# A change to a kernel

A Trainium2 kernel in raw Bass for eight cores. Each change is traced through the code before it is run; then its result is given, and at the end why.

## The inputs

From the reference program:

~~~python
kernel_name = 'mk_early_fusion_d2_tok_img768_r4_0912c6'
~~~

The reference program's inputs, by name, type and shape, before any split over the cores:

~~~text
x: float32 [32, 3, 64, 64]
txt: float32 [32, 77, 192]
L0_tok_W: float32 [192, 768]
L0_tok_b: float32 [192]
L0_attn_qkv_weight: float32 [576, 192]
L0_attn_qkv_bias: float32 [576]
L0_attn_proj_weight: float32 [192, 192]
L0_attn_proj_bias: float32 [192]
L0_ffn_gate_w: float32 [8, 192]
L0_ffn_shared_gate: float32 [2, 768, 192]
L0_ffn_shared_up: float32 [2, 768, 192]
L0_ffn_shared_down: float32 [2, 192, 768]
L0_ffn_routed_gate: float32 [8, 768, 192]
L0_ffn_routed_up: float32 [8, 768, 192]
L0_ffn_routed_down: float32 [8, 192, 768]
L1_attn_W_in: float32 [192, 1548]
L1_attn_conv_w: float32 [4, 1548]
L1_attn_theta_raw: float32 [1, 1, 12, 64, 1]
L1_attn_w_int_raw: float32 [1, 1, 6, 2, 64, 1]
L1_attn_decay_slopes: float32 [12]
L1_attn_score_scale: float32 [12]
L1_attn_score_bias: float32 [12]
L1_attn_phase_scale: float32 [12]
L1_attn_gated_norm_weight: float32 [1536]
L1_attn_W_readout: float32 [12, 128, 384]
L1_attn_W_gate: float32 [192, 1536]
L1_attn_W_out: float32 [2304, 192]
L1_ffn_ln1_g: float32 [192]
L1_ffn_ln1_b: float32 [192]
L1_ffn_qkv_w: float32 [576, 192]
L1_ffn_proj_w: float32 [192, 192]
L1_ffn_proj_b: float32 [192]
L1_ffn_ln2_g: float32 [192]
L1_ffn_ln2_b: float32 [192]
L1_ffn_gate_w: float32 [8, 192]
L1_ffn_gate_b: float32 [8]
L1_ffn_w1: float32 [8, 768, 192]
L1_ffn_b1: float32 [8, 768]
L1_ffn_w2: float32 [8, 192, 768]
L1_ffn_b2: float32 [8, 192]
~~~

## The kernel

This version passes the check below. Parts that the changes do not touch are left out, as marked.

~~~python
from contextlib import ExitStack, contextmanager
import numpy as np
import concourse.bass as bass
from concourse import mybir
F32 = mybir.dt.float32
BF16 = mybir.dt.bfloat16
I32 = mybir.dt.int32
ALU = mybir.AluOpType
ACT = mybir.ActivationFunctionType
X = mybir.AxisListType.X
NCORES = 8
BALL, NP_, NTXT, D = 32, 16, 77, 192
B = BALL // NCORES
L = NP_ + NTXT
T = B * L
TP = 124
TPG = 3
SPG = 4
GT = TP * TPG
G = T // GT
NTILE = T // TP
# ... lines 22 to 24 left out
HID, NE = 768, 8
IC = HID // 128
assert GT == SPG * L and G * GT == T and G == 1
class Core:
    def __init__(self, nc, ctx):
# ... lines 30 to 32 left out
        self.H = self.sb(ctx, "H", [TP, NTILE * D])
# ... lines 34 to 42 left out
        self.PS = ctx.enter_context(nc.psum_tensor("PS", [128, 8, 512], F32))
    def sb(self, ctx, name, shape, dt=F32):
        return ctx.enter_context(self.nc.sbuf_tensor(name, shape, dt))
# ... lines 46 to 58 left out
TTP = BALL * NTXT // NTT
# ... lines 60 to 67 left out
def embed(k, a, loads, mw):
    nc = k.nc
    KC = KP // 128
    with k.phase() as ctx:
# ... lines 72 to 97 left out
        with nc.Block() as block:
            @block.sync
            def _(sp):
# ... lines 101 to 108 left out
                for q in range(B):
                    for row, p, t, n in rows_of(q * L + NP_, NTXT):
                        sp.dma_start(k.H[p:p + n, t * D:(t + 1) * D], a["txt"][q, row:row + n, :]).then_inc(joined, 16)
                sp.wait_ge(ev, 1)
                for q in range(B):
                    for row, p, t, n in rows_of(q * L, NP_):
                        sp.dma_start(k.H[p:p + n, t * D:(t + 1) * D], tok[q * NP_ + row:q * NP_ + row + n, NTT, :]).then_inc(joined, 16)
# ... lines 116 to 123 left out
            def _(v):
# ... lines 125 to 131 left out
                for g, (tiles, p) in enumerate(groups):
                    cols = slice(tiles[0], tiles[-1] + 1)
# ... lines 134 to 147 left out
                    for x in tiles:
                        v.tensor_scalar(tok[0:p, x, :], tok[0:p, x, :], mv[0:p, x, 0:1], rs[0:p, x:x + 1],
                                        ALU.subtract, ALU.mult).then_inc(normed, 1)
# ... lines 151 to 157 left out
            def _(pe):
# ... lines 159 to 165 left out
                for q, (_, p) in enumerate(groups):
                    pe.wait_ge(am_ready, q + 1)
                    pe.transpose(k.PS[:, 4, q * TTP:q * TTP + p], am[0:p, q, 0:128], k.ident[0:p, 0:p])
                    ins = pe.transpose(k.PS[0:D1, 5, q * TTP:q * TTP + p], am[0:p, q, 128:D], k.ident[0:p, 0:p])
                ins.then_inc(turned, 1)
            @block.scalar
            def _(act):
                setup_scalar(act)
                def root(g):
                    tiles, p = groups[g]
                    cols = slice(tiles[0], tiles[-1] + 1)
# ... lines 177 to 181 left out
                for m in range(NPT):
                    act.wait_ge(mm, m + 1)
                    act.activation(tok[:, NTT + m, :], k.PS[:, m, 0:D], ACT.Copy).then_inc(ev, 1)
# ... lines 185 to 187 left out
def layernorm(k, tag, src, keep=None, gain=None, loads=None, add=None):
    nc = k.nc
    with k.phase() as ctx:
        st = k.sb(ctx, tag + "st", [TP, NTILE * 6])
        mv = k.sb(ctx, tag + "mv", [TP, NTILE * 2])
        sd = k.sb(ctx, tag + "sd", [TP, NTILE])
        rs = k.sb(ctx, tag + "rs", [TP, NTILE])
        xt = k.sb(ctx, tag + "xt", [TP, NTILE, D])
# ... lines 196 to 204 left out
        with nc.Block() as block:
# ... lines 206 to 213 left out
            if add:
                @block.gpsimd
                def _(po):
                    po.tensor_tensor(add[0][:, :], add[0][:, :], add[1][:, :], ALU.add)
            @block.vector
            def _(v):
                for t in range(NTILE):
                    v.bn_stats(st[:, t * 6:(t + 1) * 6], src[:, t * D:(t + 1) * D]).then_inc(stats, 1)
                v.wait_ge(stats, NTILE)
                for t in range(NTILE):
# ... lines 224 to 227 left out
                for t in range(NTILE):
                    dst = xt[:, t, :] if keep is None else keep[:, t * D:(t + 1) * D]
                    v.tensor_scalar(dst, src[:, t * D:(t + 1) * D], mv[:, t * 2:t * 2 + 1],
                                    rs[:, t:t + 1], ALU.subtract, ALU.mult).then_inc(xt_ready, 1)
            @block.tensor
            def _(pe):
                if keep is not None:
                    return
                for j in range(NTILE):
                    pe.wait_ge(xt_ready, j + 1)
                    pe.transpose(k.PS[:, 0, j * TP:(j + 1) * TP], xt[:, j, 0:128], k.ident[0:TP, 0:TP])
                    ins = pe.transpose(k.PS[0:D1, 1, j * TP:(j + 1) * TP], xt[:, j, 128:D], k.ident[0:TP, 0:TP])
                ins.then_inc(turned, 1)
            @block.scalar
            def _(act):
                act.wait_ge(aggr, NTILE)
# ... lines 244 to 250 left out
                for c, (dst, n) in enumerate(((k.x0, 128), (k.x1, D1))):
                    dst = dst[0:n, :]
                    if gain:
                        act.activation(dst, k.PS[0:n, c, 0:GT], ACT.Identity,
                                       scale=gb[0:n, 2 * c:2 * c + 1], bias=gb[0:n, 2 * c + 1:2 * c + 2])
                    else:
                        act.activation(dst, k.PS[0:n, c, 0:GT], ACT.Copy)
class AttentionWeights:
    def __init__(self, k, ctx, tag, w, proj):
        cols = w.shape[1]
        self.w0 = k.sb(ctx, tag + "w0", [128, cols])
        self.w1 = k.sb(ctx, tag + "w1", [128, cols])
        self.p0 = k.sb(ctx, tag + "p0", [128, D])
        self.p1 = k.sb(ctx, tag + "p1", [128, D])
        self.loads = [(self.w0[:, :], w[0:128, :]), (self.w1[:, :], w[128:256, :]), (self.p0[:, :], proj[0:128, :]),
                      (self.p1[:, :], proj[128:256, :])]
        self.w_in = nc_sem(k, tag + "w_in")
# ... lines 268 to 274 stand in the diff
    WQK = 2 * NC * 128
    WC = WQK + D
    VA = HD + 1
    RING = 4
    with k.phase() as ctx:
        w0, w1, p0, p1 = aw.w0, aw.w1, aw.p0, aw.p1
        kbd, vo = k.kbd, k.vo
        qT = k.sb(ctx, tag + "qT", [128, NC, GT])
        P = k.sb(ctx, tag + "P", [L, RING, 4, L])
        PT = k.sb(ctx, tag + "PT", [L, RING, 4, L])
        mx = k.sb(ctx, tag + "mx", [L, RING, 4])
        rz = k.sb(ctx, tag + "rz", [L, 2, HEADS])
        o = k.sb(ctx, tag + "o", [L, 2, HEADS, HD])
        oT0 = k.sb(ctx, tag + "oT0", [128, GT])
        oT1 = k.sb(ctx, tag + "oT1", [128, GT])
        sm = k.sb(ctx, tag + "sm", [128, 16])
        names = ("smooth_max", "smooth_ln", "smooth_sum", "smooth_exp", "smooth_cs", "smooth_inv", "smoothed",
# ... lines 292 to 295 left out
        SB, KB, TB, TO, OB = (0, 1, 2), (3, 4, 5), (4, 5), 3, (6, 7)
        def after(e, sem, count):
            if count > 0:
                e.wait_ge(s[sem], count)
        def ready(e):
            e.wait_ge(aw.w_in, 16 * len(aw.loads))
            if smooth:
                e.wait_ge(s["smoothed"], 4)
        def scores_of(n):
            return k.PS[0:L, SB[n % len(SB)], 0:4 * L].rearrange("p (j l) -> p j l", j=4)
        def values_of(u):
            return k.PS[0:L, OB[u // 2], (u % 2) * D:(u % 2 + 1) * D]
        def result_of(u):
            return k.PS[0:L, OB[u % 2], 0:HEADS * VA]
        with nc.Block() as block:
            @block.sync
            def _(sp):
                if sync_work:
                    sync_work(sp)
            @block.gpsimd
            def _(po):
                po.memset(oT1[D1:128, :], 0.0).then_inc(s["rows_set"], 1)
                po.wait_ge(s["rows_set"], 1)
# ... lines 319 to 324 stand in the diff
                if smooth:
                    v.wait_ge(aw.w_in, 16 * len(aw.loads))
                    for c, (ww, n) in enumerate(((w0, 128), (w1, D1))):
                        v.tensor_reduce(sm[0:n, 2 + c:3 + c], ww[0:n, :], X, ALU.max, apply_absolute_value=True).then_inc(s["smooth_max"], 1)
                    v.wait_ge(s["smooth_ln"], 4)
                    for c, n in enumerate((128, D1)):
                        v.tensor_scalar(sm[0:n, 6 + c:7 + c], sm[0:n, 6 + c:7 + c], -0.65, None, ALU.mult).then_inc(s["smooth_sum"], 1)
                    v.wait_ge(s["smooth_sum"], 2)
                    for c, n in enumerate((128, D1)):
                        v.scalar_tensor_tensor(sm[0:n, 8 + c:9 + c], sm[0:n, 4 + c:5 + c], 0.35, sm[0:n, 6 + c:7 + c],
                                               ALU.mult, ALU.add).then_inc(s["smooth_sum"], 1)
                    v.wait_ge(s["smooth_exp"], 2)
                    for c, n in enumerate((128, D1)):
                        v.tensor_scalar(sm[0:n, 10 + c:11 + c], sm[0:n, 10 + c:11 + c], 4.0 / 3.0, None, ALU.mult).then_inc(s["smooth_cs"], 1)
                    v.wait_ge(s["smooth_cs"], 2)
# ... lines 340 to 346 left out
                    for c, (xx, ww, n) in enumerate(((k.x0, w0, 128), (k.x1, w1, D1))):
                        v.tensor_scalar(ww[0:n, :], ww[0:n, :], sm[0:n, 12 + c:13 + c], None, ALU.mult).then_inc(s["smoothed"], 1)
                        v.tensor_scalar(xx[0:n, :], xx[0:n, :], sm[0:n, 14 + c:15 + c], None, ALU.mult).then_inc(s["smoothed"], 1)
                ready(v)
                def keep_k(c):
                    v.wait_ge(s["k_mm"], c + 1)
                    for j in (2, 3):
                        r = slice(32 * j, 32 * j + 32)
                        src = k.PS[r, KB[c], 0:GT].rearrange("p (s l) -> p s l", s=SPG)
                        ins = v.tensor_copy(kbd[r, c, :, j, :], src)
                    ins.then_inc(s["k_ev_v"], 1)
                def shift(n):
# ... lines 359 to 363 left out
                    v.tensor_tensor(P[:, h, :, :], scores_of(n), mx[:, h, :].unsqueeze(2).to_broadcast([L, 4, L]),
                                    ALU.subtract).then_inc(s["s_free"], 1)
                def keep_v(u):
                    v.wait_ge(s["v_mm"], 2 * (u // 2 + 1))
                    v.tensor_copy(vo[:, u, :, 0:HD], values_of(u).rearrange("p (h d) -> p h d", d=HD)).then_inc(s["v_ev"], 1)
                def normalise(u):
                    h = u % 2
                    v.wait_ge(s["o_mm"], NC * (u + 1))
                    oo = result_of(u).rearrange("p (h d) -> p h d", d=VA)
                    v.reciprocal(rz[:, h, :], oo[:, :, HD]).then_inc(s["rz_ready"], 1)
                    v.wait_ge(s["rz_ready"], u + 1)
                    after(v, "o_turned", u - 1)
                    v.tensor_tensor(o[:, h, :, :], oo[:, :, 0:HD], rz[:, h, :].unsqueeze(2).to_broadcast([L, HEADS, HD]),
                                    ALU.mult).then_inc(s["o_ready"], 1)
                for c in range(NC):
                    keep_k(c)
                for u in range(SPG):
                    keep_v(u)
                for n in range(NU):
# ... lines 383 to 390 stand in the diff
                    r = resid[:, j * D:(j + 1) * D]
                    v.tensor_tensor(r, k.PS[0:TP, SB[j], 0:D], r, ALU.add)
            @block.scalar
            def _(act):
                if smooth:
                    act.wait_ge(s["smooth_max"], 2)
                    for c, n in enumerate((128, D1)):
                        for q, src in ((0, k.gmax), (2, sm[:, 2:4])):
                            act.activation(sm[0:n, 4 + q + c:5 + q + c], src[0:n, c:c + 1], ACT.Ln).then_inc(s["smooth_ln"], 1)
                    act.wait_ge(s["smooth_sum"], 4)
                    for c, n in enumerate((128, D1)):
                        act.activation(sm[0:n, 10 + c:11 + c], sm[0:n, 8 + c:9 + c], ACT.Exp).then_inc(s["smooth_exp"], 1)
                ready(act)
                act.preload_act_table(ACT.Exp)
                def keep_q(c):
                    act.wait_ge(s["q_mm"], c + 1)
                    act.activation(qT[:, c, :], k.PS[:, SB[c], 0:GT], ACT.Copy).then_inc(s["q_ev"], 1)
                def keep_k(c):
                    act.wait_ge(s["k_mm"], c + 1)
                    for j in (0, 1):
                        r = slice(32 * j, 32 * j + 32)
                        src = k.PS[r, KB[c], 0:GT].rearrange("p (s l) -> p s l", s=SPG)
                        ins = act.activation(kbd[r, c, :, j, :], src, ACT.Copy)
                    ins.then_inc(s["k_ev_a"], 1)
# ... lines 415 to 418 left out
                def turned_p(n):
                    act.wait_ge(s["p_turned"], n + 1)
                    after(act, "o_mm", n - RING + 1)
                    act.activation(PT[:, n % RING, :, :], k.PS[0:L, TB[n % 2], 0:4 * L].rearrange("p (j l) -> p j l", j=4),
                                   ACT.Copy).then_inc(s["pt_ready"], 1)
                def turned_out(u):
                    act.wait_ge(s["o_turned"], u + 1)
                    act.activation(oT0[:, u * L:(u + 1) * L], k.PS[:, TO, 0:L], ACT.Copy)
                    act.activation(oT1[0:D1, u * L:(u + 1) * L], k.PS[0:D1, TO, L:2 * L], ACT.Copy).then_inc(s["ot_ready"], 1)
# ... lines 428 to 440 left out
            def _(pe):
                ready(pe)
                def q_or_k(half, c):
                    wc = slice((half * NC + c) * 128, (half * NC + c + 1) * 128)
                    y = k.PS[:, (SB, KB)[half][c], 0:GT]
                    pe.matmul(y, w0[:, wc], k.x0[:, :], start=True, stop=False)
                    pe.matmul(y, w1[:, wc], k.x1[:, :], start=False, stop=True).then_inc(s[("q_mm", "k_mm")[half]], 1)
                def values(u):
                    t = slice(u * L, (u + 1) * L)
# ... lines 450 to 460 left out
                def turn(n):
# ... lines 462 to 466 left out
                    for j in range(4):
                        ins = pe.transpose(k.PS[0:L, TB[n % 2], j * L:(j + 1) * L], P[:, n % RING, j, :], k.ident[0:L, 0:L])
                    ins.then_inc(s["p_turned"], 1)
                def weigh(n):
# ... lines 471 to 474 left out
                    for j in range(4):
                        hd = 4 * c + j
                        ins = pe.matmul(result_of(u)[:, hd * VA:(hd + 1) * VA], PT[:, n % RING, j, :], vo[:, u, hd, :],
                                        start=True, stop=True)
                    ins.then_inc(s["o_mm"], 1)
# ... lines 480 to 500 left out
                def project(j):
                    pe.wait_ge(s["ot_ready"], ((j + 1) * TP - 1) // L + 1)
                    t = slice(j * TP, (j + 1) * TP)
# ... lines 504 to 514 left out
SLOTS = 3
class ExpertBuffers:
    def __init__(self, k, ctx, tag, up, down, n_up, gate, gate_b=None):
# ... lines 518 to 521 left out
        self.f0 = k.sb(ctx, tag + "f0", [128, SLOTS, n_up])
        self.f1 = k.sb(ctx, tag + "f1", [128, SLOTS, n_up])
        self.fd = k.sb(ctx, tag + "fd", [128, SLOTS, IC * D])
        self.ul, self.rl = (k.sb(ctx, tag + n, [128, SLOTS, n_up], BF16) for n in ("ul", "rl"))
        self.dl = k.sb(ctx, tag + "dl", [128, SLOTS, IC * D], BF16)
        self.w_in = [nc_sem(k, tag + f"w_in{h}") for h in range(SLOTS)]
        self.up_low = nc_sem(k, tag + "up_low")
        self.down_low = nc_sem(k, tag + "down_low")
# ... lines 530 to 532 left out
        self.gbias = k.sb(ctx, tag + "gbias", [TP, NE])
        self.gate_in = nc_sem(k, tag + "gate_in")
        self.n_gate = 2 + (gate_b is not None)
    def load_gate(self, sp):
        sp.dma_start(self.g0[:, :], self.gate[0:128, :]).then_inc(self.gate_in, 16)
        sp.dma_start(self.g1[:, :], self.gate[128:D, :]).then_inc(self.gate_in, 16)
        if self.gate_b is not None:
            sp.dma_start(self.gbias[:, :], self.gate_b.to_broadcast([TP, NE])).then_inc(self.gate_in, 16)
    N_LOADS = 4
    def load(self, sp, e):
        h = e % SLOTS
        for dst, src in ((self.f0[:, h, :], self.up[e, 0:128, :]),
                         (self.f1[0:D1, h, :], self.up[e, 128:D, :]),
                         (self.f1[D1:2 * D1, h, :], self.up[e, 128:D, :]),
                         (self.fd[:, h, :].rearrange("p (c n) -> p c n", n=D),
                          self.down[e].rearrange("(c p) n -> p c n", p=128))):
# ... lines 549 to 567 stand in the diff
    def __init__(self, k, ctx, tag, cw, on_softmax, eb, b2=None, n_cols=NE):
        self.k, self.cw, self.on_softmax, self.eb, self.b2 = k, cw, on_softmax, eb, b2
        self.cwv = cw[:, :].rearrange("p (t e) -> p t e", e=n_cols)
        self.n_cols = n_cols
        self.lg, self.pr, self.key, self.cand, self.oh1, self.oh2, self.rank = (
            k.sb(ctx, tag + n, [TP, NTILE, NE]) for n in ("lg", "pr", "key", "cand", "oh1", "oh2", "rank"))
        self.r1 = k.sb(ctx, tag + "r1", [TP, 8, NTILE])
        self.l_mm = k.sem(ctx, tag + "l_mm")
        self.l_ready = k.sem(ctx, tag + "l_ready")
        self.shifted = k.sem(ctx, tag + "shifted")
        self.exp_ready = k.sem(ctx, tag + "exp_ready")
        self.step = k.sem(ctx, tag + "step")
        self.x_high = k.sem(ctx, tag + "x_high")
        self.x_low = k.sem(ctx, tag + "x_low")
        self.done = 0
        if b2 is not None:
            self.b2s = k.sb(ctx, tag + "b2s", [NTILE * NE, NTILE, D])
            self.cwT = k.sb(ctx, tag + "cwT", [NTILE * NE, TP])
# ... lines 586 to 590 left out
            self.b_added = k.sem(ctx, tag + "b_added")
    BANK = 7
    def over(self, n):
        return self.r1[:, n, :].unsqueeze(2).to_broadcast([TP, NTILE, NE])
# ... lines 595 to 597 left out
    def logits(self, pe):
        k, eb = self.k, self.eb
        pe.wait_ge(eb.gate_in, 16 * eb.n_gate)
        for t in range(NTILE):
            y = k.PS[0:TP, self.BANK, t * NE:(t + 1) * NE]
            c = slice(t * TP, (t + 1) * TP)
            pe.matmul(y, k.x0[:, c], eb.g0[:, :], start=True, stop=False)
            ins = pe.matmul(y, k.x1[0:D1, c], eb.g1[:, :], start=False, stop=True)
        ins.then_inc(self.l_mm, 1)
    def turn_weights(self, pe):
        pe.wait_ge(self.cw_ready, 1)
        pe.transpose(self.k.PS[0:NTILE * NE, self.BANK, 0:TP], self.cw[:, :],
                     self.k.ident[0:TP, 0:TP]).then_inc(self.cw_turned, 1)
    def biases(self, pe, t):
# ... lines 612 to 614 left out
        else:
            pe.wait_ge(self.b_added, t)
        pe.matmul(self.k.PS[0:TP, self.BANK, 0:D], self.cwT[:, :], self.b2s[:, t, :], start=True, stop=True).then_inc(self.b_mm, 1)
    def scalar(self, act):
        k, eb = self.k, self.eb
        act.activation(eb.xh[:, :], k.x0[:, :], ACT.Copy).then_inc(self.x_high, 1)
        act.activation(eb.xr[0:D1, :], k.x1[0:D1, :], ACT.Copy).then_inc(self.x_high, 1)
        act.preload_act_table(ACT.Exp)
        act.wait_ge(self.l_mm, 1)
        act.activation(self.lg[:, :, :], k.PS[0:TP, self.BANK, 0:NTILE * NE].rearrange("p (t e) -> p t e", e=NE),
                       ACT.Copy).then_inc(self.l_ready, 1)
        act.wait_ge(self.shifted, 1)
        act.activation(self.pr[:, :, :], self.pr[:, :, :], ACT.Exp).then_inc(self.exp_ready, 1)
    def turned_weights(self, act):
        act.wait_ge(self.cw_turned, 1)
        act.activation(self.cwT[:, :], self.k.PS[0:NTILE * NE, self.BANK, 0:TP], ACT.Copy).then_inc(self.cwT_ready, 1)
    def after(self, v, ins):
        self.done += 1
        ins.then_inc(self.step, 1)
        v.wait_ge(self.step, self.done)
    def shift(self, v):
        k, eb, lg = self.k, self.eb, self.lg
        for e in range(NE):
            ins = v.memset(self.rank[:, :, e], float(NE - e))
        self.after(v, ins)
# ... lines 640 to 642 left out
        v.tensor_tensor(eb.xl[:, :], k.x0[:, :], eb.xh[:, :], ALU.subtract).then_inc(self.x_low, 1)
        v.tensor_tensor(eb.xr[D1:2 * D1, :], k.x1[0:D1, :], eb.xr[0:D1, :], ALU.subtract).then_inc(self.x_low, 1)
        v.wait_ge(self.l_ready, 1)
        if eb.gate_b is not None:
            v.wait_ge(eb.gate_in, 16 * eb.n_gate)
            self.after(v, v.tensor_tensor(lg[:, :, :], lg[:, :, :], eb.gbias[:, :].unsqueeze(1).to_broadcast([TP, NTILE, NE]), ALU.add))
        self.after(v, v.tensor_reduce(self.r1[:, 0, :], lg[:, :, :], X, ALU.max))
        v.tensor_tensor(self.pr[:, :, :], lg[:, :, :], self.over(0), ALU.subtract).then_inc(self.shifted, 1)
    def normalise(self, v):
        v.wait_ge(self.exp_ready, 1)
        if self.on_softmax:
            self.after(v, v.tensor_reduce(self.r1[:, 1, :], self.pr[:, :, :], X, ALU.add))
            self.after(v, v.reciprocal(self.r1[:, 2, :], self.r1[:, 1, :]))
            self.after(v, v.tensor_tensor(self.pr[:, :, :], self.pr[:, :, :], self.over(2), ALU.mult))
    def best(self, v, n):
        cand, oh = self.cand, (self.oh1, self.oh2)[n]
        src = self.pr if self.on_softmax else self.lg
        if n == 1:
            self.after(v, v.scalar_tensor_tensor(self.key[:, :, :], self.oh1[:, :, :], -1e30, src[:, :, :], ALU.mult, ALU.add))
# ... lines 662 to 664 left out
        self.after(v, v.tensor_tensor(cand[:, :, :], cand[:, :, :], self.rank[:, :, :], ALU.mult))
        self.after(v, v.tensor_reduce(self.r1[:, 4, :], cand[:, :, :], X, ALU.max))
        self.after(v, v.tensor_tensor(oh[:, :, :], cand[:, :, :], self.over(4), ALU.is_equal))
    def weights(self, v):
        pr, oh1, r1 = self.pr, self.oh1, self.r1
        self.after(v, v.tensor_tensor(oh1[:, :, :], oh1[:, :, :], self.oh2[:, :, :], ALU.add))
        self.after(v, v.tensor_tensor(pr[:, :, :], pr[:, :, :], oh1[:, :, :], ALU.mult))
        self.after(v, v.tensor_reduce(r1[:, 5, :], pr[:, :, :], X, ALU.add))
        if self.on_softmax:
            self.after(v, v.tensor_scalar(r1[:, 5, :], r1[:, 5, :], 1e-8, None, ALU.add))
        self.after(v, v.reciprocal(r1[:, 6, :], r1[:, 5, :]))
        self.after(v, v.tensor_tensor(self.cwv[:, :, 0:NE], pr[:, :, :], self.over(6), ALU.mult))
        if self.b2 is not None:
            v.sem_inc(self.cw_ready, 1)
    def add_biases(self, v, t):
        v.wait_ge(self.b_mm, t + 1)
        r = self.k.H[:, t * D:(t + 1) * D]
        v.tensor_tensor(r, self.k.PS[0:TP, self.BANK, 0:D], r, ALU.add).then_inc(self.b_added, 1)
def experts(k, tag, cw, n_exp, eb, gated, on_softmax, b1=None, b2=None, sync_more=None, pool_more=None):
    nc = k.nc
    NQ = 2 if gated else 1
# ... lines 686 to 698 stand in the diff
        up_mm = k.sem(ctx, tag + "up_mm")
        act_ready = k.sem(ctx, tag + "act_ready")
        hf_ready = k.sem(ctx, tag + "hf_ready")
        hi_ready = k.sem(ctx, tag + "hi_ready")
        lo_ready = k.sem(ctx, tag + "lo_ready")
        down_mm = k.sem(ctx, tag + "down_mm")
        y_added = k.sem(ctx, tag + "y_added")
        def after(e, sem, count):
            if count > 0:
                e.wait_ge(sem, count)
        with nc.Block() as block:
            @block.sync
            def _(sp):
                router.load(sp)
                if b1 is not None:
                    sp.dma_start(b1s[:, :], b1).then_inc(b1_in, 16)
                for e in range(SLOTS, n_exp):
                    sp.wait_ge(down_mm, (e - SLOTS + 1) * IC)
                    eb.load(sp, e)
                    if sync_more and 4 <= e < 8:
                        sync_more(sp, e - 4)
# ... lines 720 to 728 stand in the diff
                    n = e * IC + c
                    h = e % SLOTS
                    if n == 0:
                        pe.wait_ge(router.x_high, 2)
                        pe.wait_ge(router.x_low, 2)
# ... lines 734 to 744 stand in the diff
                        pe.matmul(y, rh, xr[:, :], start=False, stop=False)
                        ins = pe.matmul(y, rl[:, h, w], xr[:, :], start=False, stop=True)
                    ins.then_inc(up_mm, 1)
                def second(e, c):
                    n = e * IC + c
                    h = e % SLOTS
                    pe.wait_ge(lo_ready, n + 1)
                    if c == 0:
                        pe.wait_ge(eb.down_low, e + 1)
                    w = slice(c * D, (c + 1) * D)
# ... lines 755 to 766 stand in the diff
                for n, (e, c) in enumerate(steps):
                    first(e, c)
                    if b2 is not None and e == 1 and c < IC - 1:
                        if c == 0:
                            router.turn_weights(pe)
                        elif c >= 2:
                            router.biases(pe, c - 2)
                    if n >= LAG:
                        second(*steps[n - LAG])
                for e, c in steps[-LAG:]:
                    second(e, c)
            @block.scalar
            def _(act):
                router.scalar(act)
                if b1 is not None:
                    act.wait_ge(b1_in, 16)
                act.preload_act_table(ACT.Silu if gated else ACT.Gelu)
# ... lines 784 to 803 stand in the diff
                    v.wait_ge(down_mm, (e + 1) * IC)
                    if b2 is not None and e == 1:
# ... lines 806 to 812 stand in the diff
                    for c in range(IC):
# ... lines 814 to 823 stand in the diff
                                router.normalise(v)
                            elif c in (2, 3):
                                router.best(v, c - 2)
                            elif c == 4:
                                router.weights(v)
                        if b2 is not None and e == 1 and c >= IC - NTILE:
                            v.wait_ge(y_added, TPG)
# ... lines 831 to 839 stand in the diff
NQC = KQ // 2
NZ = 1 + NKC + 2 * NQC
KS = 4
EX = 3 * HH
MAXLEN = 1024
KV_AT = (1, 2, 3, 4, 5, 6)
Q_AT = ((7, 8), (9, 10), (11, 12))
assert len(KV_AT) == NKC == 6 and len(Q_AT) == NQC and NZ == 13
def heads_of(c):
    return 4 * (c // 2) + c % 2, 4 * (c // 2) + 2 + c % 2
PART = 32
class MixerWeights:
    def __init__(self, k, ctx, tag, a):
        sb = lambda n, shape: k.sb(ctx, tag + n, shape)
        self.wi0 = sb("wi0", [128, NZ * 128])
        self.wi1 = sb("wi1", [128, NZ * 128])
# ... lines 856 to 877 left out
        self.w_in = nc_sem(k, tag + "w_in")
# ... lines 879 to 883 left out
    def load_part(self, sp, part):
        for dst, src in (self.readout_loads, self.out_loads, self.in_loads, self.gate_loads)[part]:
            sp.dma_start(dst, src).then_inc(self.readout_in if part == 0 else self.w_in, 16)
    def scale(self, po):
        po.wait_ge(self.readout_in, 16 * len(self.readout_loads))
        po.tensor_copy(self.sel3[:, :, :].rearrange("p c n -> p (c n)"), self.sel[:, :])
        for hd in range(KH):
# ... lines 891 to 893 left out
            for a, b in val:
                po.tensor_scalar(self.wr[:, hd, a:b], self.wr[:, hd, a:b], self.nw[:, hd:hd + 1], 0.5, ALU.mult, ALU.mult)
            for a, b in gate:
                po.tensor_scalar(self.wr[:, hd, a:b], self.wr[:, hd, a:b], self.nw[:, hd:hd + 1], None, ALU.mult)
def mixer_setup(k, ctx, mw):
# ... lines 899 to 912 left out
    def vector(v):
        v.memset(mw.halfpi[:, :], float(np.pi / 2))
        v.wait_ge(s["par_a"], 3)
        v.tensor_scalar(par[:, 0, :], par[:, 0, :], -2.999, -0.001, ALU.mult, ALU.add).then_inc(s["par_v"], 1)
        v.tensor_scalar(par[:, 3, :], par[:, 1, :], 1e-6, None, ALU.add).then_inc(s["par_v"], 1)
        v.scalar_tensor_tensor(hp[:, 6:7], hp[:, 2:3], 0.0, hp[:, 5:6], ALU.max, ALU.add).then_inc(s["par_v"], 1)
        v.wait_ge(s["par_v"], 3)
        v.reciprocal(par[:, 3, :], par[:, 3, :]).then_inc(s["par_v"], 1)
        v.tensor_scalar(hp[:, 7:8], hp[:, 6:7], -1.0, None, ALU.mult).then_inc(s["tw_ready"], 1)
        v.wait_ge(s["par_v"], 4)
        v.scalar_tensor_tensor(par[:, 1, :], par[:, 1, :], float(HH) ** -0.5, par[:, 3, :], ALU.mult, ALU.mult).then_inc(s["par_v"], 1)
        v.wait_ge(s["par_v"], 5)
        v.tensor_tensor(par[:, 3, :], par[:, 0, :], par[:, 2, :], ALU.mult).then_inc(s["par_ready"], 1)
    return scalar, vector
def memory_mixer(k, tag, mw):
    nc = k.nc
    NWO = 3 * NKC
    with k.phase() as ctx:
# ... lines 931 to 945 left out
        sg = k.sb(ctx, tag + "sg", [128, 3, 2, GT])
# ... lines 947 to 955 left out
        def after(e, sem, count):
            if count > 0:
                e.wait_ge(s[sem], count)
        def loaded(e):
            e.wait_ge(mw.w_in, 16 * len(mw.loads))
        with nc.Block() as block:
            @block.tensor
            def _(pe):
                loaded(pe)
                def conv(m):
                    after(pe, "z_taken", m - len(CB) + 1)
                    wc = slice(m * 128, (m + 1) * 128)
# ... lines 968 to 980 left out
                def gate(c, i):
# ... lines 982 to 984 left out
                    wc = slice(hd * 128, (hd + 1) * 128)
# ... lines 986 to 1002 left out
                def out_product(c, q):
                    pe.wait_ge(s["y_ready"], 4 * c + (1, 3, 4)[q])
                    n = 3 * c + q
                    for j in range(TPG):
                        t = slice(j * TP, (j + 1) * TP)
                        y = y0[:, c % 2, q, t] if q < 2 else y1[:, c % 2, t]
                        ins = pe.matmul(out_tile(j), y, wo[:, n, :], start=(n == 0 and j != 1), stop=(n == NWO - 1 and j != 0))
                    ins.then_inc(s["wo_mm"], 1)
# ... lines 1011 to 1038 left out
            def _(act):
                loaded(act)
                def tap(m):
                    n = KH if m == 0 else 128
                    act.wait_ge(s["z_mm"], m + 1)
                    act.activation(z[0:n, m, :], k.PS[0:n, CB[m % len(CB)], 0:GT], ACT.Copy, scale=cwt[0:n, m, KS - 1:KS]).then_inc(s["tap_a"], 1)
                def silu(m):
                    n = KH if m == 0 else 128
                    act.wait_ge(s["z_taken"], m + 1)
                    act.activation(z[0:n, m, :], z[0:n, m, :], ACT.Silu).then_inc(s["z_ready" if m <= NKC else "q_ready"], 1)
# ... lines 1049 to 1058 left out
                def norm_scale(c):
                    after(act, "run_ready", c - 1)
                    act.wait_ge(s["i_mm"], c + 1)
                    act.activation(cc[:, c % 2, :], k.PS[:, BI, 0:GT], ACT.Copy, scale=par[:, 1, c:c + 1]).then_inc(s["cc_ready"], 1)
                def gate(c, i):
# ... lines 1064 to 1066 left out
                    act.activation(sg[:, c % 3, i, :], k.PS[:, GB[n % 2], 0:GT], ACT.Silu).then_inc(s["g_ready"], 1)
# ... lines 1068 to 1077 left out
                def rest_tanh(n):
                    act.wait_ge(s["ro_mm"], 3 * n + 3)
                    after(act, "y_ready", 2 * (n - 2) + 2)
                    gr, vr = (slice(64, 128), slice(0, 64)) if n % 2 == 0 else (slice(0, 64), slice(64, 128))
# ... lines 1082 to 1114 left out
                act.preload_act_table(ACT.Silu)
# ... lines 1116 to 1145 left out
            def _(v):
                loaded(v)
                def taps(m):
# ... lines 1149 to 1152 left out
                    for q in range(1, KS):
                        ins = v.scalar_tensor_tensor(zs[:, :, q:L], ps[:, :, 0:L - q], cwt[0:n, m, KS - 1 - q:KS - q], zs[:, :, q:L],
                                                     ALU.mult, ALU.add)
                        if q < KS - 1:
                            ins.then_inc(s["tap_v"], 1)
                            v.wait_ge(s["tap_v"], 2 * m + q)
                    ins.then_inc(s["z_taken"], 1)
                def weights():
                    v.wait_ge(s["sp_ready"], 1)
                    v.scalar_tensor_tensor(st[:, :], st[:, :], 0.0, sa[:, :], ALU.max, ALU.add).then_inc(s["sp_v"], 1)
                    v.wait_ge(s["sp_v"], 1)
                    v.tensor_tensor(st[:, :], st[:, :], tw[:, :], ALU.mult).then_inc(s["sp_v"], 1)
# ... lines 1165 to 1167 left out
                    v.tensor_tensor_scan(pd[:, :], mask[0:KH, :], pw[:, :], 0.0, ALU.mult, ALU.add).then_inc(s["id_v"], 1)
# ... lines 1169 to 1172 left out
                def split_sums():
                    rest = rn[PART:PART + KH, :]
                    high, mid, low = (parts[q * PART:q * PART + KH, 1, :] for q in range(3))
                    v.wait_ge(s["parts_set"], 1)
                    v.wait_ge(s["id_ready"], 1)
                    v.tensor_copy(high, pd[:, :]).then_inc(s["sum_parts_v"], 1)
                    v.wait_ge(s["sum_parts_v"], 1)
                    v.tensor_tensor(rest, pd[:, :], high, ALU.subtract).then_inc(s["sum_parts_v"], 1)
# ... lines 1181 to 1183 left out
                    v.tensor_tensor(low, rest, mid, ALU.subtract).then_inc(s["sum_parts_ready"], 1)
                def weighted(c):
                    after(v, "rot_ready", c - 1)
                    v.wait_ge(s["w_mm"], c + 1)
                    v.tensor_tensor(kvw[:, c % 2, :], z[:, KV_AT[c], :], k.PS[:, BW, 0:GT], ALU.mult).then_inc(s["kvw_ready"], 1)
                def phase(c):
# ... lines 1190 to 1192 left out
                    v.scalar_tensor_tensor(a, a, 1.0, r[:, c, :], ALU.add, ALU.mult).then_inc(s["newton"], 1)
                    v.wait_ge(s["newton"], c * 2 + 1)
                    v.scalar_tensor_tensor(a, a, 2.0, r[:, c, :], ALU.subtract, ALU.mult).then_inc(s["newton"], 1)
                    v.wait_ge(s["newton"], c * 2 + 2)
                    after(v, "rot_ready", c - 1)
                    v.scalar_tensor_tensor(cs[:, c % 2, 1, :], z[:, KV_AT[c], :], par[:, 3, c:c + 1], a, ALU.mult, ALU.mult).then_inc(s["phi_ready"], 1)
                def running(c):
                    p = c % 2
                    v.wait_ge(s["rot_ready"], c + 1)
                    for h in range(2):
                        v.tensor_tensor_scan(ri[:, p, h, :], mask[:, :], ri[:, p, h, :], 0.0, ALU.mult, ALU.add).then_inc(s["run_v"], 1)
                    v.wait_ge(s["cc_ready"], c + 1)
                    v.wait_ge(s["run_v"], c * 2 + 2)
                    v.tensor_tensor(ri[:, p, :, :], ri[:, p, :, :], cc[:, p, :].unsqueeze(1).to_broadcast([128, 2, GT]), ALU.mult).then_inc(s["run_ready"], 1)
                def match(c):
                    p = c % 2
                    v.wait_ge(s["prod_ready"], c + 1)
                    for i, hd in enumerate(heads_of(c)):
                        w = slice(64 * i, 64 * i + 64)
                        v.tensor_tensor(f[0:64, hd, :], ma[w, p, 0, :], mb[w, p, 1, :], ALU.add)
                        v.tensor_tensor(f[64:128, hd, :], ma[w, p, 1, :], mb[w, p, 0, :], ALU.subtract).then_inc(s["f_ready"], 1)
                def gated(c):
                    v.wait_ge(s["g_ready"], 2 * c + 2)
                    for i, hd in enumerate(heads_of(c)):
                        v.wait_ge(s["f_ready"], 2 * c + i + 1)
                        ins = v.tensor_tensor(f[:, hd, :], f[:, hd, :], sg[:, c % 3, i, :], ALU.mult)
                    ins.then_inc(s["h_ready"], 1)
                def values(n):
# ... lines 1221 to 1223 left out
                    v.scalar_tensor_tensor(y0[:, c % 2, i, :], t0[:, i, :], 1.0, k.PS[:, RO[(3 * n) % len(RO)], 0:GT], ALU.add, ALU.mult).then_inc(s["y_ready"], 1)
                def rest(n):
# ... lines 1226 to 1228 left out
                    vr = slice(0, 64) if i == 0 else slice(64, 128)
                    v.scalar_tensor_tensor(y1[vr, c % 2, :], t1[vr, :], 1.0, k.PS[vr, RO[(3 * n + 2) % len(RO)], 0:GT], ALU.add, ALU.mult).then_inc(s["y_ready"], 1)
# ... lines 1231 to 1235 left out
                for c in range(NKC):
# ... lines 1237 to 1243 left out
                    if c >= 2:
                        match(c - 2)
                        gated(c - 2)
                running(NKC - 1)
                for c in range(NKC - 2, NKC):
                    match(c)
                    gated(c)
# ... lines 1251 to 1256 left out
                for j in range(TPG):
                    h = k.H[:, j * D:(j + 1) * D]
                    v.tensor_tensor(h, out_tile(j), h, ALU.add)
            @block.gpsimd
            def _(po):
                loaded(po)
                po.memset(parts[:, :, :], 0.0).then_inc(s["parts_set"], 1)
                def split_weights():
                    rest = mb[PART:PART + KH, 0, 0, :]
                    high, mid, low = (parts[q * PART:q * PART + KH, 0, :] for q in range(3))
                    po.wait_ge(s["parts_set"], 1)
                    po.wait_ge(s["pw_ready"], 1)
                    po.tensor_copy(high, pw[:, :]).then_inc(s["parts_v"], 1)
                    po.wait_ge(s["parts_v"], 1)
                    po.tensor_tensor(rest, pw[:, :], high, ALU.subtract).then_inc(s["parts_v"], 1)
# ... lines 1272 to 1274 left out
                    po.tensor_tensor(low, rest, mid, ALU.subtract).then_inc(s["parts_ready"], 1)
                    po.wait_ge(s["parts_ready"], 1)
                def rotate(c):
# ... lines 1278 to 1281 left out
                    po.tensor_tensor(ri[:, p, :, :], cs[:, p, :, :], kvw[:, p, :].unsqueeze(1).to_broadcast([128, 2, GT]), ALU.mult).then_inc(s["rot_ready"], 1)
                def products(c):
# ... lines 1284 to 1288 left out
                    for m, q in ((ma, 0), (mb, 1)):
                        qq = z[:, Q_AT[c // 2][q], :].unsqueeze(1).to_broadcast([128, 2, GT])
                        ins = po.tensor_tensor(m[:, p, :, :], ri[:, p, :, :], qq, ALU.mult)
                    ins.then_inc(s["prod_ready"], 1)
# ... lines 1293 to 1299 left out
                for n in range(KH):
                    hd = heads_of(n // 2)[n % 2]
                    po.tensor_tensor(f[:, hd, :], f[:, hd, :], rs[:, :], ALU.mult).then_inc(s["hn_ready"], 1)
def program(nc, a, out):
    with ExitStack() as ctx:
        k = Core(nc, ctx)
        mw = MixerWeights(k, ctx, "mm_", a)
        with ExitStack() as part:
            eb = ExpertBuffers(k, part, "ex1_", a["ex1_up"], a["ex1_down"], 2 * HID, a["rt1_gate"])
            cw = k.sb(part, "cw1", [TP, NTILE * (NE + 2)])
            aw = AttentionWeights(k, part, "at1_", a["at1_w"], a["at1_proj"])
            def first_loads(sp):
                aw.load(sp)
                eb.load_gate(sp)
                for e in range(SLOTS):
# ... lines 1315 to 1324 stand in the diff
        memory_mixer(k, "mm_", mw)
        with ExitStack() as part:
            k.Zr = k.sb(part, "Zr", [TP, NTILE * D])
            aw = AttentionWeights(k, part, "at2_", a["at2_w"], a["at2_proj"])
            eb = ExpertBuffers(k, part, "ex2_", a["ex2_up"], a["ex2_down"], HID, a["rt2_gate"], a["rt2_gate_b"])
            cw = k.sb(part, "cw2", [TP, NTILE * NE])
            def second_loads(sp):
                eb.load_gate(sp)
                for e in range(SLOTS):
# ... lines 1334 to 1343 stand in the diff
def store(k, out):
    nc = k.nc
    with k.phase() as ctx:
        with nc.Block() as block:
            @block.sync
            def _(sp):
                sp.dma_start(out.rearrange("b l d -> (b l) d").rearrange("(t p) d -> p t d", p=TP),
                             k.H[:, :].rearrange("p (t d) -> p t d", d=D)).then_inc(k.stored, 16)
                sp.wait_ge(k.stored, 16)
def layout(x):
    def col(v, n=1):
        return v.reshape(-1, n)
    def heads32(w):
        p = np.zeros((HEADS, 32) + w.shape[1:], w.dtype)
        p[:, 0:HD] = w.reshape((HEADS, HD) + w.shape[1:])
# ... lines 1359 to 1423 left out
    a["ex2_b1"] = x["L1_ffn_b1"].reshape(NE * IC, 128).T
    a["ex2_down"] = x["L1_ffn_w2"].transpose(0, 2, 1)
    half = NTILE
    a["ex2_b2"] = np.zeros((half, NE, half, D), np.float32)
    for t in range(half):
        a["ex2_b2"][t, :, t] = x["L1_ffn_b2"]
    a["ex2_b2"] = a["ex2_b2"].reshape(half * NE, half, D)
# ... lines 1431 to 1440 left out
    for core in range(NCORES):
# ... lines 1442 to 1450 left out
~~~

## The check

Each version is built for the chip and then run in the instruction-level simulator with its race detector on. The run must end, and the outputs must be finite and agree with the reference within bounds. A version can fail by a data race, a semaphore race, a deadlock, NaN or inf, wrong values, a read of memory that it has not written, or a refusal by the build. The simulator fills memory that was never written with NaN and refuses most reads of bytes that still belong to an earlier tile. The race detector takes semaphore waits and drains, with what follows from them, as order. Queue order serves between TensorE's matmuls and transposes, except in the row-tile case below; on another engine it does not order a compute instruction's write after an earlier compute instruction's read, whatever the distance. It also counts as data races, when nothing orders them, two engines on one PSUM bank and 32-partition quadrant, reads included; two matmuls from different row tiles of one tiling mode into one bank and quadrant; and two Pool instructions in which different Q7 cores both read or both write the same 16 partitions, the cores being counted from each operand's start partition. A wait on an engine's compute instruction covers its earlier compute instructions. Most reads of SBUF or PSUM bytes last written under another tensor's name are refused, padding included.

## Change 1, to the kernel above

~~~diff
--- before.py
+++ after.py
@@ -268,7 +268,7 @@
     def load(self, sp):
         for dst, src in self.loads:
             sp.dma_start(dst, src).then_inc(self.w_in, 16)
-def attention(k, tag, resid, aw, smooth=False, sync_work=None, pool_work=None, vector_work=None):
+def attention(k, tag, resid, aw, smooth=False, sync_work=None, pool_work=None):
     nc = k.nc
     NC = HEADS // 4
     NU = SPG * NC
@@ -319,6 +319,8 @@
                 po.memset(oT1[D1:D1 + 1, :], 1.0).then_inc(s["ones_set"], 1)
                 po.wait_ge(s["ones_set"], 1)
                 if pool_work:
+                    if smooth:
+                        po.wait_ge(s["smoothed"], 4)
                     pool_work(po)
             @block.vector
             def _(v):
@@ -383,8 +385,6 @@
                     shift(n)
                     if n >= 5 and n % NC == 2:
                         normalise(n // NC - 1)
-                if vector_work:
-                    vector_work(v)
                 normalise(SPG - 1)
                 for j in range(TPG):
                     v.wait_ge(s["y_mm"], j + 1)
@@ -549,19 +549,13 @@
             sp.dma_start(dst, src).then_inc(self.w_in[h], 16)
     def high(self, full, h, cols):
         return full[:, h, cols].bitcast(BF16)[:, 1::2]
-    def low_up(self, po, e):
+    def low(self, po, e):
         h = e % SLOTS
         every = slice(0, self.n_up)
         po.wait_ge(self.w_in[h], 16 * self.N_LOADS * (e // SLOTS + 1))
         po.tensor_tensor(self.ul[:, h, :], self.f0[:, h, :], self.high(self.f0, h, every), ALU.subtract)
         po.tensor_tensor(self.rl[:, h, :], self.f1[:, h, :], self.high(self.f1, h, every), ALU.subtract).then_inc(self.up_low, 1)
-    def first_low_down(self, v):
-        for e in range(SLOTS - 1):
-            self.low_down(v, e)
-    def low_down(self, v, e):
-        h = e % SLOTS
-        v.wait_ge(self.w_in[h], 16 * self.N_LOADS * (e // SLOTS + 1))
-        v.tensor_tensor(self.dl[:, h, :], self.fd[:, h, :], self.high(self.fd, h, slice(0, IC * D)), ALU.subtract).then_inc(self.down_low, 1)
+        po.tensor_tensor(self.dl[:, h, :], self.fd[:, h, :], self.high(self.fd, h, slice(0, IC * D)), ALU.subtract).then_inc(self.down_low, 1)
 def nc_sem(k, name):
     return k.nc.alloc_semaphore(name)
 class Router:
@@ -686,13 +680,19 @@
     LAG = 2
     NB = 3
     NCW = cw.shape[1] // NTILE
-    assert IC % 2 == 0 and IC % NB == 0
+    GATE = (0, 1)
+    UP = (2, 3, Router.BANK) if gated else (0, 1, 2, 3)
+    assert IC % NB == 0
+    def up_bank(n):
+        return k.PS[:, UP[n % len(UP)], 0:GT]
+    def down_tile(e, j):
+        bank, half = ((4, 0), (4, 1), (5, 0), (6, 0), (6, 1), (5, 1))[e % 2 * TPG + j]
+        return k.PS[0:TP, bank, half * D:(half + 1) * D]
     with k.phase() as ctx:
         xh, xl, xr, f0, f1, fd, ul, rl, dl = eb.xh, eb.xl, eb.xr, eb.f0, eb.f1, eb.fd, eb.ul, eb.rl, eb.dl
         router = Router(k, ctx, tag + "rt_", cw, on_softmax, eb, b2, NCW)
         b1s = k.sb(ctx, tag + "b1s", [128, n_exp * IC])
         sg = k.sb(ctx, tag + "sg", [128, 2, GT])
-        hf = k.sb(ctx, tag + "hf", [128, 2, GT])
         hi = k.sb(ctx, tag + "hi", [128, NB, GT], BF16)
         lo = k.sb(ctx, tag + "lo", [128, NB, GT], BF16)
         b1_in = k.sem(ctx, tag + "b1_in")
@@ -720,9 +720,9 @@
             @block.gpsimd
             def _(po):
                 for e in range(SLOTS, n_exp):
-                    eb.low_up(po, e)
-                    if pool_more and e == 7:
-                        pool_more(po)
+                    eb.low(po, e)
+                if pool_more:
+                    pool_more(po)
             @block.tensor
             def _(pe):
                 def first(e, c):
@@ -734,11 +734,15 @@
                     if c == 0:
                         pe.wait_ge(eb.w_in[h], 16 * eb.N_LOADS * (e // SLOTS + 1))
                         pe.wait_ge(eb.up_low, e + 1)
-                    after(pe, hf_ready, n - 1)
+                    if gated:
+                        after(pe, act_ready, n - 1)
+                    after(pe, lo_ready, n - len(UP) + 1)
+                    if UP[n % len(UP)] == Router.BANK and n < len(UP):
+                        pe.wait_ge(router.l_ready, 1)
                     for q in range(NQ):
                         w = slice(q * HID + c * 128, q * HID + (c + 1) * 128)
                         uh, rh = eb.high(f0, h, w), eb.high(f1, h, w)
-                        y = k.PS[:, 2 * (c % 2) + q, 0:GT]
+                        y = k.PS[:, GATE[n % 2], 0:GT] if q < NQ - 1 else up_bank(n)
                         pe.matmul(y, uh, xh[:, :], start=True, stop=False)
                         pe.matmul(y, uh, xl[:, :], start=False, stop=False)
                         pe.matmul(y, ul[:, h, w], xh[:, :], start=False, stop=False)
@@ -755,12 +759,12 @@
                     dh = eb.high(fd, h, w)
                     for j in range(TPG):
                         if c == 0:
-                            after(pe, y_added, (e - 1) * TPG + j + 1)
-                        y = k.PS[0:TP, 4 + j, 0:D]
+                            after(pe, y_added, (e - 2) * TPG + j + 1)
+                        y = down_tile(e, j)
                         t = slice(j * TP, (j + 1) * TP)
-                        pe.matmul(y, hi[:, c % NB, t], dh, start=(c == 0), stop=False)
+                        pe.matmul(y, hi[:, c % NB, t], dh, start=(c == 0 and j != 1), stop=False)
                         pe.matmul(y, hi[:, c % NB, t], dl[:, h, w], start=False, stop=False)
-                        ins = pe.matmul(y, lo[:, c % NB, t], dh, start=False, stop=(c == IC - 1))
+                        ins = pe.matmul(y, lo[:, c % NB, t], dh, start=False, stop=(c == IC - 1 and j != 0))
                     ins.then_inc(down_mm, 1)
                 steps = [(e, c) for e in range(n_exp) for c in range(IC)]
                 router.logits(pe)
@@ -784,20 +788,18 @@
                 for e in range(n_exp):
                     for c in range(IC):
                         n = e * IC + c
-                        bank = 2 * (c % 2)
                         act.wait_ge(up_mm, n + 1)
                         if gated:
                             after(act, hf_ready, n - 1)
-                            act.activation(sg[:, c % 2, :], k.PS[:, bank, 0:GT], ACT.Silu).then_inc(act_ready, 1)
+                            act.activation(sg[:, n % 2, :], k.PS[:, GATE[n % 2], 0:GT], ACT.Silu).then_inc(act_ready, 1)
                         else:
-                            after(act, lo_ready, n - 1)
-                            act.activation(hf[:, c % 2, :], k.PS[:, bank, 0:GT], ACT.Gelu,
+                            act.activation(up_bank(n), up_bank(n), ACT.Gelu,
                                            bias=b1s[:, e * IC + c:e * IC + c + 1]).then_inc(hf_ready, 1)
                         if b2 is not None and n == IC:
                             router.turned_weights(act)
                         act.wait_ge(hf_ready, n + 1)
                         after(act, down_mm, n - NB + 1)
-                        act.activation(hi[:, c % NB, :], hf[:, c % 2, :], ACT.Copy).then_inc(hi_ready, 1)
+                        act.activation(hi[:, c % NB, :], up_bank(n), ACT.Copy).then_inc(hi_ready, 1)
             @block.vector
             def _(v):
                 def add(e):
@@ -806,7 +808,7 @@
                         v.wait_ge(router.b_added, NTILE)
                     for j in range(TPG):
                         r = k.H[:, j * D:(j + 1) * D]
-                        v.scalar_tensor_tensor(r, k.PS[0:TP, 4 + j, 0:D], cw[:, j * NCW + e:j * NCW + e + 1], r,
+                        v.scalar_tensor_tensor(r, down_tile(e, j), cw[:, j * NCW + e:j * NCW + e + 1], r,
                                                ALU.mult, ALU.add).then_inc(y_added, 1)
                 router.shift(v)
                 for e in range(n_exp):
@@ -814,10 +816,8 @@
                         n = e * IC + c
                         if gated:
                             v.wait_ge(act_ready, n + 1)
-                            after(v, lo_ready, n - 1)
-                            v.tensor_tensor(hf[:, c % 2, :], sg[:, c % 2, :], k.PS[:, 2 * (c % 2) + 1, 0:GT],
-                                            ALU.mult).then_inc(hf_ready, 1)
-                        if c == LAG - 1 and e > 0:
+                            v.tensor_tensor(up_bank(n), sg[:, n % 2, :], up_bank(n), ALU.mult).then_inc(hf_ready, 1)
+                        if c == LAG and e > 0:
                             add(e - 1)
                         if e == 0:
                             if c == 1:
@@ -831,9 +831,7 @@
                             router.add_biases(v, c - IC + NTILE)
                         v.wait_ge(hi_ready, n + 1)
                         after(v, down_mm, n - NB + 1)
-                        v.tensor_tensor(lo[:, c % NB, :], hf[:, c % 2, :], hi[:, c % NB, :], ALU.subtract).then_inc(lo_ready, 1)
-                        if c == IC - 1 and e + SLOTS - 1 < n_exp:
-                            eb.low_down(v, e + SLOTS - 1)
+                        v.tensor_tensor(lo[:, c % NB, :], up_bank(n), hi[:, c % NB, :], ALU.subtract).then_inc(lo_ready, 1)
                 add(n_exp - 1)
 KH, KQ, HH = 12, 6, 64
 NKC = KH // 2
@@ -1315,10 +1313,10 @@
                     eb.load(sp, e)
             def first_low(po):
                 for e in range(SLOTS):
-                    eb.low_up(po, e)
+                    eb.low(po, e)
             embed(k, a, first_loads, mw)
             layernorm(k, "ln1_", k.H)
-            attention(k, "at1_", k.H, aw, smooth=True, pool_work=first_low, vector_work=eb.first_low_down)
+            attention(k, "at1_", k.H, aw, smooth=True, pool_work=first_low)
             layernorm(k, "ln2_", k.H)
             experts(k, "ex1_", cw, NE + 2, eb, True, True, sync_more=mw.load_part, pool_more=mw.scale)
         layernorm(k, "ln3_", k.H)
@@ -1334,10 +1332,10 @@
                     eb.load(sp, e)
             def second_low(po):
                 for e in range(SLOTS):
-                    eb.low_up(po, e)
+                    eb.low(po, e)
             layernorm(k, "ln4_", k.H, keep=k.Zr, loads=aw.load)
             layernorm(k, "ln5_", k.Zr, gain=(a["ln1_g"], a["ln1_b"]))
-            attention(k, "at2_", k.Zr, aw, sync_work=second_loads, pool_work=second_low, vector_work=eb.first_low_down)
+            attention(k, "at2_", k.Zr, aw, sync_work=second_loads, pool_work=second_low)
             layernorm(k, "ln6_", k.Zr, gain=(a["ln2_g"], a["ln2_b"]), add=(k.H, k.Zr))
             experts(k, "ex2_", cw, NE, eb, False, False, b1=a["ex2_b1"], b2=a["ex2_b2"])
         store(k, out)
~~~

### Trace

1. The hunks, in order.
 - `attention`: drops `vector_work`. Pool now waits `smoothed` >= 4 before `pool_work` when smooth.
 - `ExpertBuffers`: `low_up` and `low_down` merge into `low` on Pool, which writes `ul`, `rl`, `dl` and increments `up_low`, `down_low`.
 - `experts` set-up: `GATE` banks 0, 1; `UP` banks 2, 3, 7 (gated) or 0 to 3; `down_tile` in banks 4, 5, 6; `hf` is removed.
 - Pool loop: `eb.low` for every e, then `pool_more`.
 - `first`: waits on `act_ready`, `lo_ready`, `l_ready`; new output banks.
 - `second`: `y_added` wait moves from e-1 to e-2; new tile, new start/stop flags.
 - Scalar: Silu from `GATE`, Gelu in place in PSUM, `hi` from `up_bank`.
 - Vector: product in place in PSUM, `add(e - 1)` at `c == LAG`, `lo` from `up_bank`, no `low_down`.
 - `program`: call arguments.

2. Attention and Pool. The vector engine formerly ran `first_low_down` for e = 0, 1, and later `low_down(v, e + SLOTS - 1)`. Does every `dl` slot still get written? `first_low` runs e = 0, 1, 2; the expert Pool loop runs e = 3 to n_exp-1. `second` waits `eb.down_low, e + 1`, and `down_low` rises once per `low` call in order, so slot e is covered. The added wait needs `smoothed` = 4: the vector loop runs c = 0, 1 with two increments each, total 4. It closes.

3. Could Pool overwrite `ul` or `dl` still being read? `low(po, 3)` waits `w_in[0]` >= 16*4*2 = 128. The load of expert 3 is issued only after `down_mm` >= (3-3+1)*6 = 6, when all six `second(0, c)` have completed. Earlier `first(0, c)` matmuls are earlier PE instructions, covered by the same wait. For the last, e = 9, the load waits `down_mm` >= 42, which is expert 6, the previous holder of slot 0. The count on `w_in` cannot run ahead, because that load follows `second`, which waited on `down_low`, which Pool raised after its own `w_in` wait. Closed.

4. `pool_more` now follows the whole loop. `mw.scale` waits `readout_in`, filled by `sync_more(sp, 0)` at e = 4 on the sync engine, which does not wait on Pool's scale in the printed lines. No cycle.

5. Up banks, gated, by hand. n = 0 uses GATE 0, UP 2; n = 1 GATE 1, UP 3; n = 2 GATE 0, UP 7; n = 3 GATE 1, UP 2. Before n = 2, `after(pe, act_ready, 1)` covers Silu of n = 0 on GATE 0. Before n = 3, `after(pe, lo_ready, 1)` covers `lo` of n = 0, and `lo` follows `hi_ready`, which covers `hi`. Bank 7 at n = 2 holds router logits; `router.l_ready` >= 1 is the Scalar copy out of it. Logits matmuls are PE's own, earlier in queue. In the ungated case bank 7 is outside `UP`, and n = 4 waits `lo_ready` >= 1. For a late trip, n = 59: `lo_ready` >= 57 covers n = 56, the same bank (59 mod 3 = 56 mod 3). Closed.

6. Operand legality. `v.tensor_tensor(up_bank(n), sg[...], up_bank(n))` and the `lo` subtraction each have one PSUM input, within the Trainium skill's PSUM rule that a VectorE instruction takes at most one. The in-place results are fp32, a 4-byte write. The product, `hi` and `lo` run in the order `hf_ready`, `hi_ready`, `lo_ready`, so Scalar and Vector do not meet on one up bank. `hi` is rewritten only after `down_mm` n-2; its other reader, `lo` of n-3, is implied by that `second`, which waited `lo_ready`. `sg[:, n % 2, :]` at n waits `hf_ready` n-1, the product of n-2. Fine.

7. Accumulation bits in `down_tile`. Tile j = 0 of even e is bank 4 half 0 with start; j = 1 is bank 4 half 1 without start. On PE, j = 0 at c = 0 comes first and clears the bank's bits, so j = 1 overwrites. Bank 6 is alike for odd e. Bank 5 holds j = 2 of both parities, half 0 for even and half 1 for odd, each with start. Does the start of `second(1, 0)` break expert 0's sum? PE issues `second(0, 5)` before `second(1, 0)`, so that sum is finished; only bits are cleared, not data. Values survive.

8. Bank sharing between PE and Vector. Bank 5 serves two consecutive experts. At e = 1, c = 0, j = 2, `after(pe, y_added, (e - 2) * TPG + j + 1)` gives -3 + 3 = 0, so no wait is issued. PE then writes bank 5, columns 192 to 383, partitions 0 to 123. Vector's `add(0)` reads `down_tile(0, 2)`, bank 5, columns 0 to 191, the same quadrants. Is there another order between them?

9. First direction, read before write. `add(0)` runs on Vector at n = 8 (`c == LAG`, e = 1). PE's `second(1, 0)` waits `lo_ready` >= 7, which is Vector's `lo` of n = 6, issued before `add(0)`. The preceding `first(1, 2)`, n = 8, waits `act_ready` >= 7 and `lo_ready` >= 6, earlier still. `down_low` >= 2 comes from Pool. None of these covers `add(0)`.

10. Second direction, write before read. `add(0)` waits `down_mm` >= 6, raised by `second(0, 5)`; Vector at n = 8 has also waited `act_ready` >= 9, hence `up_mm` >= 9, which is `first(1, 2)`. PE issues `second(1, 0)` after `first(1, 2)`. Nothing Vector waited on covers it. The two accesses are unordered both ways.

11. A middle trip, e = 2: `second(2, 0)`, j = 2, waits `y_added` >= 3, which is `add(0)`; `add(1)` reads bank 5 half 1 at n = 14, again uncovered. Last gated, e = 9: waits `y_added` >= 24, while `add(8)` ends at 27. The old wait of (e-1)*3 + j + 1 would have covered it. The Trainium skill's PSUM page says collisions are per bank and 32-partition quadrant, disjoint columns included, so separate halves do not help.

12. Banks 4 and 6 for contrast: at e = 2, j = 0, could `add(0)` still be reading bank 4 half 1? `second(2, 0)` waits `lo_ready` >= 13, after `add(0)` on Vector. Ordered. In ex2, `add_biases` at e = 1, c >= 3 waits `y_added` >= 3, met by `add(0)` at c = 2. No deadlock shows: `add(e - 1)` needs `second(e - 1, 5)`, issued before `first(e, 2)`.

13. Weighing: slots, bits, up banks and semaphores close. The bank 5 overlap of PE's `second(e, 0)` with Vector's `add(e - 1)` is unordered on every schedule, first at e = 1 of `ex1_`, and the detector counts two engines on one bank and quadrant as a data race. The expected failure is that race.

Verdict before the run: it fails with a data race (chance of passing: 4 in 100).

### Result

The version failed with a data race.

~~~text
PsumBankConflict: PSUM bank conflict (core 0): DVE READ(PS) and the earlier PE WRITE(PS) both use PSUM bank 5, partitions 0-31, and nothing orders them: the earlier instruction is PE instruction #366 and engine DVE is only synchronized with PE instructions through #338.
Prior Instruction I-1343 :  PE Matmult out=[dt.float32@PS_set+2752:[[4096, 124], [1, 192]]] in=[dt.bfloat16@ex1_fd_set+2689:[[6912, 128], [2, 192]], dt.bfloat16@ex1_lo_set+620:[[1116, 128], [1, 124]]] start_tensor_calc=False stop_tensor_calc=False tile_size=(128, 128) tile_position=(0, 0)  update:S[ex1_down_mm]++1
Current Instruction I-2980 : DVE TensorScalarPtr out=[dt.float32@H_set+384:[[576, 124], [1, 192]]] in=[dt.float32@PS_set+2560:[[4096, 124], [1, 192]], dt.float32@cw1_set+20:[[30, 124], [1, 1]], dt.float32@H_set+384:[[576, 124], [1, 192]]] op0=AluOpType.mult reverse0=False op1=AluOpType.add reverse1=False apply_transpose=False is_tensor_scalar_addr=False is_scalar_tensor_tensor=True is_tensor_tensor_scan=False negate_second_output=False  update:S[ex1_y_added]++1
~~~

## Trying a fix

Steps 8 to 11 found this. PE #366 writes element 2752, bank 5 half 1, for expert 1; the DVE read at 2560 is `add(0)`, half 0, synchronized only through #338. Only j = 2 shares its bank across neighbouring experts, so it alone needs the wait on `add(e - 1)`.

~~~diff
--- before.py
+++ after.py
@@ -760,5 +760,5 @@
                     for j in range(TPG):
                         if c == 0:
-                            after(pe, y_added, (e - 2) * TPG + j + 1)
+                            after(pe, y_added, (e - (1 if j == TPG - 1 else 2)) * TPG + j + 1)
                         y = down_tile(e, j)
                         t = slice(j * TP, (j + 1) * TP)
~~~

For j = 2 the count becomes 3e, so all of `add(e - 1)` precedes the bank 5 write. No cycle appears: `add(e - 1)` at c = 2 needs `first(e, 2)` and `second(e - 1, 5)`, both issued before `second(e, 0)`. Banks 4 and 6 stay ordered through `lo_ready`. A second fault hidden in the in-place PSUM path or left-out lines remains the main risk. Chance of passing: 88 in 100.

The patched version passed the check.

The run confirms that order on `y_added` ends the report and leaves no other one; it was not run on a chip. The patch cures the fault: for j = 2 the count 3e puts all of `add(e - 1)` before the bank 5 write. It gives up the overlap of that tile with `add(e - 1)`. At `c == 0` the other two tiles are issued before the wait and keep it; what PE issues later stands behind the wait. Another place is `down_tile`, but when gated one more bank would have to come from `UP` or `GATE`, since the eight are all in use.

## Why change 1 failed

The deciding rule, in the check and on the Trainium skill's PSUM page, is bank and 32-partition quadrant, disjoint columns included. Before the change each tile had a bank of its own, `4 + j`, guarded by `(e - 1) * TPG + j + 1`. By that page a chip would raise an error and mostly give wrong reads if the accesses overlapped in time (not run).

The trace in hindsight. Steps 8 to 10 decided it and hold: the wait count of 0 at e = 1, and the absence of any order in either direction between the PE write to bank 5 and `add(0)`. The message names a matmul of `second(1, 1)`, where the trace named `second(1, 0)`. Both are unordered with that read: #366 minus #338 is 28, which fits 9 + 10 + 9 matmuls for `second(1, 0)`, `first(1, 3)` and `second(1, 1)`. In the patched version the wait at c = 0 covers both, since PE issues `second(1, 1)` later. Step 4 spoke for the printed lines alone. The later trips in step 11 were not reached by the first report; the patched version ran through them without one.

To carry over. When accumulators are packed into half banks and a reuse wait is moved back by one iteration, check for each bank and 32-partition quadrant, not each column range, that the iterations sharing it are still ordered with the engine that reads it.
